# A change to a kernel

A Trainium2 kernel in Tile. Each change is traced through the code before it is run; then its result is given, and at the end why.

## The inputs

From the reference program:

~~~python
kernel_name = 'mk_conv_attn_hybrid_d4_conv_nchw256_e68af1'
~~~

The reference program's inputs, by name, type and shape:

~~~text
x: float32 [4, 256, 32, 32]
L0_conv_norm_g: float32 [256]
L0_conv_norm_b: float32 [256]
L0_conv_in_w: float32 [772, 256]
L0_conv_conv_w: float32 [512, 4]
L0_conv_conv_b: float32 [512]
L0_conv_dt_bias: float32 [4]
L0_conv_A_log: float32 [4]
L0_conv_Dp: float32 [4]
L0_conv_rms_w: float32 [256]
L0_conv_out_w: float32 [256, 256]
L0_conv_se1_w: float32 [64, 256]
L0_conv_se1_b: float32 [64]
L0_conv_se2_w: float32 [256, 64]
L0_conv_se2_b: float32 [256]
L1_conv_g_w: float32 [1, 256]
L1_conv_g_b: float32 [1]
L1_conv_theta_w: float32 [1, 256]
L1_conv_theta_b: float32 [1]
L1_conv_phi_w: float32 [1, 256]
L1_conv_phi_b: float32 [1]
L1_conv_w_w: float32 [256, 1]
L1_conv_w_b: float32 [256]
L1_conv_bn_gamma: float32 [256]
L1_conv_bn_beta: float32 [256]
L2_attn_Wq: float32 [256, 256]
L2_attn_bq: float32 [256]
L2_attn_Wk: float32 [256, 256]
L2_attn_bk: float32 [256]
L2_attn_Wv: float32 [256, 256]
L2_attn_bv: float32 [256]
L2_ffn_Wg: float32 [256, 8]
L2_ffn_bg: float32 [8]
L2_ffn_W1: float32 [8, 256, 1024]
L2_ffn_b1: float32 [8, 1024]
L2_ffn_W2: float32 [8, 1024, 256]
L2_ffn_b2: float32 [8, 256]
L3_attn_W_qk: float32 [2, 256, 256]
L3_attn_b_qk: float32 [2, 256]
L3_attn_W_v: float32 [256, 256]
L3_attn_b_v: float32 [256]
L3_attn_gamma: float32 [256]
L3_attn_beta: float32 [256]
L3_ffn_U_i: float32 [256, 256]
L3_ffn_V_i: float32 [256, 256]
L3_ffn_b_i: float32 [256]
L3_ffn_U_f: float32 [256, 256]
L3_ffn_V_f: float32 [256, 256]
L3_ffn_b_f: float32 [256]
L3_ffn_U_c: float32 [256, 256]
L3_ffn_V_c: float32 [256, 256]
L3_ffn_b_c: float32 [256]
L3_ffn_U_o: float32 [256, 256]
L3_ffn_V_o: float32 [256, 256]
L3_ffn_b_o: float32 [256]
~~~

## The kernel

This version passes the check below. Parts that the changes do not touch are left out, as marked.

~~~python
from contextlib import ExitStack
from types import SimpleNamespace
import concourse.bass as bass
import concourse.tile as tile
from concourse import mybir
from concourse._compat import with_exitstack
from concourse.masks import make_identity, make_lower_triangular, make_upper_triangular
F32 = mybir.dt.float32
BF16 = mybir.dt.bfloat16
I32 = mybir.dt.int32
AF = mybir.ActivationFunctionType
ALU = mybir.AluOpType
AX = mybir.AxisListType
PSUM = bass.MemoryType.PSUM
DRAM = bass.MemoryType.DRAM
P = 128
B = 4
L = 1024
T = B * L
D = 256
C = D // P
W = 512
NBLK = T // W
BPI = L // W
NT = T // P
TPI = L // P
TPB = W // P
EPS = 1e-5
NH = 4
HD = 64
NXBC = 4
DCONV = 4
NSE = 64
E = 8
HID = 1024
NHC = HID // P
TW = 256
SUB = TW // P
NE = NT - TPI
EARLY = (2 * NE * P - E * (TW - 1)) // TW
TILES = (2 * T + E * (TW - 1)) // TW - EARLY
FIRM = 2 * T // TW + E // 2 - EARLY
G = 16
AWAY = 1024.0
NMOE = C * HID + NHC * D + NHC + D
NG = 3
NJ = 4
SG = 8
COLS = {
# ... lines 50 to 53 left out
ROWS = {
# ... lines 55 to 57 left out
NCOL = sum(COLS.values())
NROW = sum(ROWS.values())
IN_ORDER = {
    mybir.EngineType.PE, mybir.EngineType.DVE, mybir.EngineType.Activation, mybir.EngineType.Pool
}
NW = {"w_l0": 260 + 512 + 256 + 64, "w_l2": 768 + 8, "w_l3": 768, "w_u": 768, "w_v": 768}
ZDT = D + NH
def _bc(ap, axis, n):
    a = ap.unsqueeze(axis)
    shape = list(a.shape)
    shape[axis] = n
    return a.to_broadcast(shape)
def _setup(s):
    nc = s.nc
    cols = s.const.tile([P, NCOL], F32, name="cols")
    nc.scalar.dma_start(cols, s.d["cols"])
    rows = s.const.tile([P, NROW], F32, name="rows")
    nc.scalar.dma_start(rows, s.d["rows"].to_broadcast([P, NROW]))
    s.col, s.row = {}, {}
    for held, sizes, src in ((s.col, COLS, cols), (s.row, ROWS, rows)):
        at = 0
# ... lines 79 to 81 left out
    s.ident = s.const.tile([P, P], F32, name="ident")
    make_identity(nc, s.ident)
    s.upper = s.const.tile([P, P], F32, name="upper")
    make_upper_triangular(nc, s.upper, diag=True)
    s.lower = s.const.tile([P, P], F32, name="lower")
    make_lower_triangular(nc, s.lower, diag=False)
    s.ones = s.const.tile([P, P], F32, name="ones")
    nc.vector.memset(s.ones, 1.0)
    s.rank = s.const.tile([P, E], F32, name="rank")
    for e in range(E):
        nc.vector.memset(s.rank[:, e : e + 1], float(E - e))
    s.power = s.const.tile([P, TPI], F32, name="power")
    nc.vector.memset(s.power, -0.5)
    s.xn = s.dram.tile([T + P, D + 2], F32, name="xn")
    s.xn_early = s.dram.tile([NE * P, D + 2], F32, name="xn_early")
    s.acc = s.dram.tile([T + P, D], F32, name="acc")
    zero = s.const.tile([P, D + 2], F32, name="zero")
# ... lines 99 to 101 left out
def _weights(s, name):
    w = s.wpool.tile([P, C, NW[name]], F32, name=name, tag="w")
    s.nc.scalar.dma_start(w, s.d[name].rearrange("(k p) n -> p k n", p=P))
    return w
def _moments(s, pool, src, n):
    nc = s.nc
    mv = pool.tile([P, n, 2], F32, name=f"mv{n}", bufs=3)
    for j in range(n):
        stats = pool.tile([P, nc.vector.BN_STATS_DIM], F32, name="stats", bufs=4)
        nc.vector.bn_stats(stats, src(j))
        nc.vector.bn_aggr(mv[:, j, :], stats)
    return mv
def _normalise(s, pool, dst, src, mv):
    _scaled(s, dst, src, mv, _rstd(s, pool, mv))
def _rstd(s, pool, mv):
    n = mv.shape[1]
    rstd = pool.tile([P, n], F32, name=f"rstd{n}", bufs=3)
    s.nc.gpsimd.tensor_scalar_add(rstd, mv[:, :, 1], EPS)
    s.nc.gpsimd.tensor_tensor(rstd, rstd, s.power[:, :n], ALU.pow)
    return rstd
def _scaled(s, dst, src, mv, rstd):
    for j in range(dst.shape[1]):
        s.nc.vector.tensor_scalar(
            dst[:, j, :], src[:, j, :], mv[:, j, 0:1], rstd[:, j : j + 1],
            ALU.subtract, ALU.mult,
        )
def _turn(s, p, src, k):
    for j in range(src.shape[1]):
        s.nc.tensor.transpose(p[:, j, :], src[:, j, bass.ts(k, P)], s.ident)
def _layer0_and_1(s):
    nc, tc = s.nc, s.tc
    off = DCONV - 1
    with ExitStack() as ctx:
        keep = ctx.enter_context(tc.tile_pool(name="l0_keep", bufs=1))
        w = keep.tile([P, C, NW["w_l0"]], F32, name="w_l0")
        nc.scalar.dma_start(w, s.d["w_l0"].rearrange("(k p) n -> p k n", p=P))
        se2 = keep.tile([NSE, D], F32, name="se2")
        nc.scalar.dma_start(se2, s.d["w_se2"])
        wide = keep.tile([P, 5, D], F32, name="wide")
# ... lines 141 to 143 left out
        v = SimpleNamespace(
# ... lines 145 to 147 left out
            of_x=keep.tile([P, NT, C, 3], F32, name="of_x"),
            of_y=keep.tile([P, NT, 3], F32, name="of_y"),
            xbc=[keep.tile([P, NXBC, off + L], F32, name=f"xbc{b}") for b in range(B)],
            zs=[keep.tile([P, TPI, D], F32, name=f"zs{b}") for b in range(B)],
            dtr=keep.tile([P, NT, NH], F32, name="dtr"),
            ss=keep.tile([P, NT], F32, name="ss"),
# ... lines 154 to 162 left out
        with ExitStack() as body:
            pools = SimpleNamespace(
                scan=body.enter_context(tc.tile_pool(name="ssm", bufs=2)),
                out=body.enter_context(tc.tile_pool(name="out", bufs=2)),
                ps=body.enter_context(tc.tile_pool(name="ssm_ps", bufs=2, space=PSUM)),
# ... lines 168 to 174 left out
def _project(s, v, keep):
    nc, tc = s.nc, s.tc
    off = DCONV - 1
    with ExitStack() as ctx:
        one = ctx.enter_context(tc.tile_pool(name="proj_one", bufs=1))
        pool = ctx.enter_context(tc.tile_pool(name="proj", bufs=2))
        ps = ctx.enter_context(tc.tile_pool(name="proj_ps", bufs=3, space=PSUM))
        turner = one.tile([P, C, 3 + P], F32, name="turner")
# ... lines 183 to 186 left out
        held = {}
        def load(i):
            b, t0 = divmod(i * W, L)
            x = pool.tile([P, C, W], F32, name="x", bufs=3)
            for k in range(C):
                nc.sync.dma_start(x[:, k, :], s.d["x"][b, k * P : (k + 1) * P, t0 : t0 + W])
            for j in range(TPB):
                n = i * TPB + j
                p = ps.tile([P, C, 3 + P], F32, name="p_x", bufs=2)
# ... lines 196 to 203 left out
            un = pool.tile([P, TPB, D], F32, name="un")
# ... lines 205 to 207 left out
        def turn(i):
            u = pool.tile([P, C, W], F32, name="u")
            for k in range(C):
                p = ps.tile([P, W], F32, name="p_w", bufs=4)
                _turn(s, p.rearrange("p (j t) -> p j t", t=P), held[i], k)
                nc.scalar.activation(
                    u[:, k, :], p, AF.Identity,
                    bias=s.col["norm_b"][:, k : k + 1], scale=s.col["norm_g"][:, k : k + 1],
                )
            held[i] = u
        def project(i):
            u = held.pop(i)
            b, t0 = divmod(i * W, L)
            for j in range(TPB):
                n = t0 // P + j
                p = ps.tile([P, ZDT], F32, name="p_z", bufs=2)
# ... lines 224 to 229 left out
            for m in range(NXBC):
                p = ps.tile([P, W], F32, name="p_w", bufs=4)
# ... lines 232 to 236 left out
        def convolve(b):
            for m in range(NXBC):
                x = v.xbc[b][:, m, :]
                acc = pool.tile([P, L], F32, name="acc")
# ... lines 241 to 263 left out
def _decays(s, keep, pool, ps, dtr):
    nc, tc = s.nc, s.tc
    shape = [P, NT, NH]
    dt = keep.tile(shape, F32, name="dt")
    a = keep.tile(shape, F32, name="a")
    head = keep.tile(shape, F32, name="head")
    total = keep.tile(shape, F32, name="total")
    tail = keep.tile(shape, F32, name="tail")
    e = pool.tile(shape, F32, name="e", bufs=1)
    nc.vector.scalar_tensor_tensor(e, dtr, -1.0, dtr, ALU.mult, ALU.max)
    nc.scalar.activation(e, e, AF.Exp, scale=-1.0)
    e1 = pool.tile(shape, F32, name="e1", bufs=1)
    nc.vector.tensor_scalar_add(e1, e, 1.0)
    num = pool.tile(shape, F32, name="num", bufs=1)
    nc.scalar.activation(num, e1, AF.Ln)
    none = pool.tile(shape, F32, name="none", bufs=1)
    nc.vector.tensor_single_scalar(none, e1, 1.0, ALU.is_equal)
    nc.vector.tensor_add(num, num, none)
    den = pool.tile(shape, F32, name="den", bufs=1)
# ... lines 283 to 287 left out
    na = pool.tile([P, NH], F32, name="na")
# ... lines 289 to 291 left out
    for mat, dst in ((s.upper, head), (s.ones, total), (s.lower, tail)):
        p = ps.tile([P, ZDT], F32, name="p_z", bufs=2)[:, : NT * NH]
# ... lines 294 to 297 left out
def _scan(s, v, pools, b):
    nc, pool, ps = s.nc, pools.scan, pools.ps
    (a, head), xbc, zs = v.decay, v.xbc[b], v.zs[b]
    off = DCONV - 1
    state = pool.tile([P, NH, HD], F32, name="state")
    for c in range(TPI):
# ... lines 304 to 306 left out
        ptr = ps.tile([P, 4, P], F32, name="ptr")
# ... lines 308 to 310 left out
        xb = pool.tile([P, 3, P], F32, name="xb")
        nc.scalar.copy(xb, ptr[:, :3, :])
        gm = pool.tile([P, P], F32, name="gm")
        nc.vector.tensor_mul(gm, ptr[:, 3, :], s.upper)
        xh = xb[:, :2, :].rearrange("p c (h d) -> p (c h) d", d=HD)
        au = pool.tile([P, NH, P], F32, name="au")
        for h in range(NH):
            nc.scalar.mul(au[:, h, :], s.upper, a[:, n, h : h + 1])
        pd = ps.tile([P, NH, P], F32, name="pd", bufs=1)
        nc.tensor.matmul(pd, s.lower, au, start=True, stop=True)
        m_h = pool.tile([P, NH, P], F32, name="m_h")
        nc.scalar.activation(m_h, pd, AF.Exp)
        nc.vector.tensor_mul(m_h, m_h, _bc(gm, 1, NH))
        xdt = pool.tile([P, NH, HD], F32, name="xdt")
        nc.gpsimd.tensor_mul(xdt, xh, _bc(v.dt[:, n, :], 2, HD))
        py = ps.tile([P, NH, HD], F32, name="py", bufs=1)
        for h in range(NH):
            nc.tensor.matmul(py[:, h, :], m_h[:, h, :], xdt[:, h, :], start=True, stop=True)
        y = pool.tile([P, NH, HD], F32, name="y")
        nc.gpsimd.tensor_mul(y, xh, _bc(s.row["Dp"], 2, HD))
        nc.vector.tensor_add(y, y, py)
        xw = pool.tile([P, NH, HD], F32, name="xw")
        nc.gpsimd.tensor_mul(xw, xh, _bc(v.tail[:, n, :], 2, HD))
        pst = ps.tile([P, 2, NH, HD], F32, name="pst")
        if c > 0:
            nc.tensor.matmul(pst[:, 0], cT, state, start=True, stop=True)
            y_in = pool.tile([P, NH, HD], F32, name="y_in")
# ... lines 338 to 347 left out
        sq = pool.tile([P, D], F32, name="sq")
        nc.scalar.activation(sq, zs[:, c, :], AF.Square, accum_out=v.ss[:, n : n + 1])
def _out(s, v, pools, b):
    nc, pool, ps = s.nc, pools.out, pools.ps
    def small(*shape):
        return ps.tile([P, W], F32, name="p_o")[: shape[0], : shape[1]]
    rstd = pool.tile([P, TPI], F32, name="rstd")
    nc.gpsimd.tensor_scalar(rstd, v.ss[:, bass.ts(b, TPI)], 1.0 / D, EPS, ALU.mult, ALU.add)
    nc.gpsimd.tensor_tensor(rstd, rstd, s.power, ALU.pow)
    yT = pool.tile([P, C, L], F32, name="yT", bufs=1)
    part = pool.tile([P, C, BPI], F32, name="part")
    for i in range(BPI):
        diag = pool.tile([P, TPB, P], F32, name="diag")
# ... lines 361 to 373 left out
    pooled = pool.tile([P, C], F32, name="pooled")
# ... lines 375 to 382 left out
    mean = pool.tile([P, C], F32, name="mean")
# ... lines 384 to 387 left out
    hdn = pool.tile([NSE, P], F32, name="hdn")
# ... lines 389 to 391 left out
    att = pool.tile([P, D], F32, name="att")
# ... lines 393 to 395 left out
    w = pool.tile([P, C, D + 3], F32, name="w_att")
    nc.vector.tensor_mul(w[:, :, :D], v.w_out, _bc(att, 1, C))
    for k in range(C):
        for j in range(3):
            junk = pool.tile([P, D], F32, name="junk")
# ... lines 401 to 413 left out
def _layer1(s, v):
    nc, tc = s.nc, s.tc
    with ExitStack() as ctx:
        pool = ctx.enter_context(tc.tile_pool(name="l1", bufs=1))
        ps = ctx.enter_context(tc.tile_pool(name="l1_ps", bufs=1, space=PSUM))
        def new(name, *shape):
            return pool.tile([P, *shape], F32, name=name)
# ... lines 421 to 434 left out
        dots = ps.tile([P, B], F32, name="dots")
        nc.tensor.matmul(dots, s.ones, dot, start=True, stop=True)
        y = s.l1_y = s.const.tile([P, NT], F32, name="l1_y")
# ... lines 438 to 442 left out
        def total(name, values):
            p = ps.tile([P, 1], F32, name=name)
            nc.tensor.matmul(p, s.ones, values, start=True, stop=True)
            mean = new(f"{name}_mean", 1)
            nc.vector.tensor_scalar_mul(mean, p, 1.0 / T)
            return mean
# ... lines 449 to 460 left out
        p = ps.tile([P, D], F32, name="p_row")
# ... lines 462 to 465 left out
        s.l1_row = s.const.tile([P, D], F32, name="l1_row")
        nc.vector.tensor_copy(s.l1_row, p)
def _layer2_attention(s):
# ... lines 469 to 474 left out
    mine = own.enter_context(tc.tile_pool(name="choice", bufs=2))
    one = own.enter_context(tc.tile_pool(name="choice_ps", bufs=1, space=PSUM))
    with ExitStack() as ctx:
        keep = ctx.enter_context(tc.tile_pool(name="l2_keep", bufs=1))
        pool = ctx.enter_context(tc.tile_pool(name="l2", bufs=2))
        ps = ctx.enter_context(tc.tile_pool(name="l2_ps", bufs=2, space=PSUM))
        def wide():
            return ps.tile([P, W], F32, name="p_w", bufs=3)
        def slim():
            return wide()[:, :D]
        def single():
            return one.tile([P, W], F32, name="p_one")
        m_qk = keep.tile([P, C, D], F32, name="m_qk")
        b_qk = keep.tile([P, C], F32, name="b_qk")
# ... lines 489 to 502 left out
        def front(b):
            v = SimpleNamespace(
                u=pool.tile([P, C, L], F32, name="u"), q=pool.tile([P, C, L], F32, name="q"),
                v=pool.tile([P, TPI, D], F32, name="v"),
            )
            un = {}
            def norm(i, parts=1):
                n = b * TPI + i * TPB
                un[i] = pool.tile([P, TPB, D], F32, name="un")
# ... lines 512 to 522 left out
            def turn(i):
                for k in range(C):
                    p = wide()
                    _turn(s, p.rearrange("p (j t) -> p j t", t=P), un[i], k)
                    dst = v.u[:, k, bass.ts(i, W)]
                    if k % 2:
                        nc.vector.tensor_copy(dst, p)
                    else:
                        nc.scalar.copy(dst, p)
            def query(i):
                for m in range(C):
                    p = wide()
                    for k in range(C):
                        nc.tensor.matmul(
                            p, m_qk[:, k, bass.ts(m, P)], v.u[:, k, bass.ts(i, W)],
                            start=k == 0, stop=k == C - 1,
                        )
                    nc.scalar.activation(
                        v.q[:, m, bass.ts(i, W)], p, AF.Identity, bias=b_qk[:, m : m + 1]
                    )
            def value(i):
                for n in range(i * TPB, (i + 1) * TPB):
                    p = slim()
                    for k in range(C):
                        nc.tensor.matmul(
                            p, v.u[:, k, bass.ts(n, P)], wv[:, k, :],
                            start=k == 0, stop=k == C - 1,
                        )
                    nc.vector.tensor_add(v.v[:, n, :], p, s.row["bv"])
# ... lines 552 to 556 left out
        def give(first, last, pool=mine, wide=wide):
            lg = pool.tile([P, TPB, E], F32, name="lg")
            xn = pool.tile([P, TPB, D + 2], F32, name="xn")
            xnT = pool.tile([P, C, W], F32, name="xnT", bufs=1)
            def slim():
                return wide()[:, :D]
            held = {}
            def moments(lo, hi):
                mine = s.rows[:, lo:hi, :]
                nc.sync.dma_start(s.acc[lo * P : hi * P, :].rearrange("(j p) d -> p j d", p=P), mine)
                mv = _moments(s, pool, lambda j: mine[:, j, :], hi - lo)
                held[lo] = mv, _rstd(s, pool, mv)
            def scaled(lo, hi):
                _scaled(s, xn[:, lo - first : hi - first, :D], s.rows[:, lo:hi, :], *held[lo])
            def norm(lo, hi):
                moments(lo, hi)
                scaled(lo, hi)
            def turn(lo, hi):
                for k in range(C):
                    p = wide()[:, : (hi - lo) * P]
                    _turn(
                        s, p.rearrange("p (j t) -> p j t", t=P),
                        xn[:, lo - first : hi - first, :D], k,
                    )
                    nc.scalar.copy(xnT[:, k, (lo - first) * P : (hi - first) * P], p)
            def logits(lo, hi):
                at = slice(lo - first, hi - first)
                p = slim()[:, : TPB * E].rearrange("p (j e) -> p j e", e=E)
                for j in range(lo - first, hi - first):
                    for k in range(C):
                        nc.tensor.matmul(
                            p[:, j, :], xnT[:, k, bass.ts(j, P)], w_gate[:, k, :],
                            start=k == 0, stop=k == C - 1,
                        )
                nc.vector.tensor_add(lg[:, at, :], p[:, at, :], _bc(s.row["bg"], 1, hi - lo))
            def choose():
                _choose(s, pool, lg, xn[:, :, D:], s.plan.picks[:, first:last])
                for held in (s.xn, s.xn_early)[: 2 if last <= NE else 1]:
                    nc.sync.dma_start(
                        held[first * P : last * P, :].rearrange("(j p) d -> p j d", p=P), xn
                    )
            def rank():
                both = _both(s, pool, first, last)
                _before(s, both, first, last)
                _left(s, _rank(s, pool, both, slim(), first, last), first, last)
# ... lines 602 to 606 left out
        def scores(g):
            b, j = divmod(g, TPI)
            v = images[b]
            p = ps.tile([P, BPI, W], F32, name="p_s")
# ... lines 611 to 616 left out
            top = pool.tile([P, 1], F32, name="top", bufs=4)
            nc.vector.tensor_reduce(top, p, AX.XY, ALU.max)
            nc.vector.tensor_scalar_mul(top, top, -scale)
            pr = pool.tile([P, L], F32, name="pr")
            total = pool.tile([P, 1], F32, name="total", bufs=4)
# ... lines 622 to 627 left out
        def turned(pr):
            prT = pool.tile([P, TPI, P], F32, name="prT")
            for h in range(BPI):
                p = wide()
                for m in range(TPB):
                    nc.tensor.transpose(
                        p[:, bass.ts(m, P)], pr[:, bass.ts(h * TPB + m, P)], s.ident
                    )
                dst = prT[:, h * TPB : (h + 1) * TPB, :].rearrange("p n t -> p (n t)")
                if h % 2:
                    nc.scalar.copy(dst, p)
                else:
                    nc.vector.tensor_copy(dst, p)
            return prT
        def product(g, prT, total):
            p = slim()
            for n in range(TPI):
                nc.tensor.matmul(
                    p, prT[:, n, :], images[g // TPI].v[:, n, :], start=n == 0, stop=n == TPI - 1
                )
            nc.vector.scalar_tensor_tensor(
                s.rows[:, g, :], p, total, s.rows[:, g, :], ALU.mult, ALU.add
            )
# ... lines 651 to 654 left out
        now, before = scores(0), None
        aside, given = [], []
# ... lines 657 to 681 left out
def _layer2_experts(s, beside):
    nc, tc, v = s.nc, s.tc, s.plan
    with ExitStack() as ctx:
        pool = ctx.enter_context(tc.tile_pool(name="moe", bufs=2))
        ps = ctx.enter_context(tc.tile_pool(name="moe_ps", bufs=2, space=PSUM))
        s.fetch.pools.append(pool)
        def aside(k):
            if k == 0:
                p = ps.tile([P, 2, TILES * SUB], F32, name="p_t", bufs=1)
                _table(s, pool, p, v.late)
            if k == EARLY // 2:
                beside()
# ... lines 694 to 702 left out
def _choose(s, pool, lg, gate, picks):
# ... lines 704 to 706 left out
    for i in range(2):
        pick = picks[:, :, i, :]
        top = pool.tile([P, TPB], F32, name=f"top{i}")
# ... lines 710 to 712 left out
        first = pool.tile([P, TPB], F32, name=f"first{i}")
# ... lines 714 to 723 left out
def _both(s, pool, first, last):
    v = s.plan
    both = pool.tile([P, TPB, E], F32, name="both")
    s.nc.vector.tensor_add(both, v.picks[:, first:last, 0, :], v.picks[:, first:last, 1, :])
    return both
def _before(s, both, first, last):
    v = s.plan
    for n in range(first + 1, last + 1):
        s.nc.vector.tensor_add(v.before[:, n, :], v.before[:, n - 1, :], both[:, n - 1 - first, :])
def _tile_weights(s, tab):
    nc, v = s.nc, s.plan
    n = tab.tiles
    past = v.past[:, :n, :]
    nc.vector.tensor_tensor(past, _bc(tab.end, 1, n), _bc(v.by_tile[:, :n], 2, E), ALU.is_le)
    expert = v.expert[:, :n]
    nc.vector.tensor_reduce(expert, past, AX.X, ALU.add)
    nc.vector.tensor_scalar_min(expert, expert, float(E - 1))
    nc.vector.scalar_tensor_tensor(
        tab.weights, expert, float(P), v.slot.to_broadcast([P, n]), ALU.mult, ALU.add
    )
def _of_picks(s, pool, name, values, n):
    nc, v = s.nc, s.plan
    small = pool.tile([P, E], BF16, name=f"{name}_e")
    nc.vector.tensor_copy(small, values)
    mine = pool.tile([P, 2 * n, E], BF16, name="mine", bufs=1)
    nc.vector.tensor_mul(
        mine, v.picks[:, :n].rearrange("p n i e -> p (n i) e"), _bc(small, 1, 2 * n)
    )
    which = pool.tile([P, 2 * n], F32, name=name, bufs=1)
    nc.vector.tensor_reduce(which, mine, AX.X, ALU.add)
    return which
def _plan_early(s, pool, slim):
# ... lines 756 to 770 left out
    stop = pool.tile([P, E], F32, name="stop")
# ... lines 772 to 799 left out
def _rank(s, pool, both, p, first, last):
# ... lines 801 to 805 left out
    own = pool.tile([P, TPB, 2, E], F32, name="own")
# ... lines 807 to 809 left out
    number = pool.tile([P, TPB, 2], F32, name="number")
    nc.vector.tensor_reduce(number, own, AX.X, ALU.add)
    whole = pool.tile([P, TPB, 2], I32, name="whole")
    nc.vector.tensor_scalar_add(whole, number, -1.0)
    bits = pool.tile([P, TPB, 2], I32, name="bits")
# ... lines 815 to 817 left out
    lane = pool.tile([P, TPB, 2], F32, name="lane")
    nc.vector.scalar_tensor_tensor(lane, half, -float(P), number, ALU.mult, ALU.add)
    return lane
def _left(s, lane, first, last):
    for n in range(first, last):
        for i in range(2):
            s.nc.vector.tensor_scalar(
                s.plan.left[:, n, i, :], s.plan.lanes, lane[:, n - first, i : i + 1], 1.0 - 2 * i,
                ALU.is_equal, ALU.mult,
            )
def _iota(s, pool, name, n, step, base=0, by_part=0, dtype=F32):
    v = pool.tile([P, n], dtype, name=name)
    s.nc.gpsimd.iota(
        v, pattern=[[step, n]], base=base, channel_multiplier=by_part,
        allow_small_or_imprecise_dtypes=True,
    )
    return v
def _table(s, pool, p_t, tab):
# ... lines 836 to 841 left out
    for g in range(2 * n // G):
        at = bass.ts(g, G)
        own = pool.tile([P, G, h], BF16, name="own")
# ... lines 845 to 847 left out
        right = pool.tile([P, G, 2, h], BF16, name="right")
# ... lines 849 to 858 left out
    at = pool.tile([P, 2, h], F32, name="at", bufs=1)
    nc.scalar.activation(at, p_t, AF.Abs)
    none = pool.tile([P, h], F32, name="none", bufs=1)
    nc.vector.tensor_scalar(none, at[:, 0, :], 0.0, v.spare, ALU.is_equal, ALU.mult)
    nc.vector.tensor_add(none, none, at[:, 0, :])
    row = pool.tile([P, h], F32, name="row", bufs=1)
# ... lines 865 to 868 left out
def _plan_constants(s, pool):
    nc = s.nc
    v = s.plan = SimpleNamespace()
    v.picks = pool.tile([P, NT, 2, E], BF16, name="picks")
    v.half = pool.tile([P, NT, 2], F32, name="half")
    v.left = pool.tile([P, NT, 2, P], BF16, name="left")
    v.before = pool.tile([P, NT + 1, E], F32, name="before")
# ... lines 876 to 878 left out
    ):
        setattr(v, name, pool.tile([P, *shape], F32, name=name))
    v.used = pool.tile([P, 1], I32, name="used")
    for name, tokens, tiles in (("early", NE, EARLY), ("late", NT, TILES)):
# ... lines 883 to 886 left out
        ):
            setattr(tab, key, pool.tile([P, *shape], dtype, name=f"{name}_{key}"))
# ... lines 889 to 894 left out
    v.slot = _iota(s, pool, "slot", 1, 0, by_part=1)
    v.slot1 = _iota(s, pool, "slot1", 1, 0, base=1, by_part=1)
    v.spare = _iota(s, pool, "spare", 1, 0, base=T + 1, by_part=1)
    v.tile_of = pool.tile([P, 2 * NT], BF16, name="tile_of")
# ... lines 899 to 902 left out
def _fetch(s, pool):
    nc = s.nc
    f = s.fetch = SimpleNamespace(pools=[pool], held=[], got=[], asked=0)
    def at(v, n):
        return bass.IndirectOffsetOnAxis(v[:, n : n + 1], 0)
    def weights(tab, i):
        k = f.asked % 3
        wt = f.pools[k // 2].tile([P, NMOE], F32, name=f"wt{k}", bufs=1)
        nc.gpsimd.indirect_dma_start(
            out=wt, out_offset=None, in_=s.d["moe"], in_offset=at(tab.weights, i)
        )
        f.asked += 1
        f.held.append(wt)
    def rows(tab, i):
        got = []
        for j in range(SUB):
            r = pool.tile([P, D + 2], F32, name=f"r{j}", bufs=4)
            nc.gpsimd.indirect_dma_start(
                out=r, out_offset=None, in_=tab.xn, in_offset=at(tab.rows, i * SUB + j)
            )
            got.append(r)
        f.got.append(got)
    f.weights, f.rows, f.at = weights, rows, at
def _fetch_first(s, tiles):
    s.fetch.rows(*tiles[0])
    s.fetch.weights(*tiles[0])
    for tile in tiles[1:3]:
        s.fetch.rows(*tile)
    s.fetch.weights(*tiles[1])
def _expert_tiles(s, pool, ps, tiles, aside=None):
    nc, tc, f = s.nc, s.tc, s.fetch
    def turn(rows):
        p_x = ps.tile([P, C, TW], F32, name="p_x", bufs=1)
        for j in range(SUB):
            for k in range(C):
                nc.tensor.transpose(
                    p_x[:, k, bass.ts(j, P)], rows[j][:, bass.ts(k, P)], s.ident
                )
        xT = pool.tile([P, C, TW], F32, name="xT")
        nc.vector.tensor_copy(xT, p_x)
        return xT
    xT = turn(f.got[0])
    for i, (tab, number) in enumerate(tiles):
        wt, mine = f.held.pop(0), f.got.pop(0)
# ... lines 947 to 956 left out
        hT = pool.tile([P, NHC, TW], F32, name="hT")
        for m in range(NHC):
            ph = ps.tile([P, TW], F32, name="ph")
# ... lines 960 to 966 left out
        for j in range(SUB):
            n = number * SUB + j
            po = ps.tile([P, D], F32, name="po")
# ... lines 970 to 973 left out
            gate = pool.tile([P, 3], F32, name="gate", bufs=4)
# ... lines 975 to 980 left out
            y = pool.tile([P, D], F32, name="y", bufs=4)
# ... lines 982 to 987 left out
def _layer3_attention(s):
# ... lines 989 to 991 left out
    with ExitStack() as ctx:
        u, a, lam, b_q = s.u, s.a, s.lam, s.b_q
        keep = ctx.enter_context(tc.tile_pool(name="l3_keep", bufs=1))
        wqT = keep.tile([P, C, D], F32, name="w_q")
        nc.scalar.dma_start(wqT, s.d["w_q"].rearrange("(k p) n -> p k n", p=P))
        bn = keep.tile([P, C, B, nc.vector.BN_STATS_DIM], F32, name="bn_stats")
        for k in range(C):
            nc.gpsimd.tensor_scalar_mul(b_q[:, k, :], s.ones, s.col["b_q"][:, k : k + 1])
        with ExitStack() as body:
            pool = body.enter_context(tc.tile_pool(name="l3", bufs=2))
            ps = body.enter_context(tc.tile_pool(name="l3_ps", bufs=2, space=PSUM))
            def front(b):
                un = pool.tile([P, TPI, D], F32, name="un")
                mine = s.rows[:, b * TPI : (b + 1) * TPI, :]
                for i in range(BPI):
# ... lines 1007 to 1011 left out
                    for k in range(C):
                        p = ps.tile([P, W], F32, name="p_w")
# ... lines 1014 to 1019 left out
                key = pool.tile([P, C, L], F32, name="key")
                total = pool.tile([P, C], F32, name="total")
                for m in range(C):
                    p = ps.tile([P, BPI, W], F32, name="p_k")
# ... lines 1024 to 1030 left out
                    top = pool.tile([P, 1], F32, name="top", bufs=4)
                    nc.vector.tensor_reduce(top, p, AX.XY, ALU.max, negate=True)
                    nc.scalar.activation(
                        key[:, m, :], p.rearrange("p i w -> p (i w)"), AF.Exp, bias=top,
                        accum_out=total[:, m : m + 1],
                    )
                nc.vector.reciprocal(total, total)
                return b, un, key, total
            def back(b, un, key, total):
                kt = pool.tile([P, TPI, D], F32, name="kt")
                for n in range(0, TPI, 2):
                    p = ps.tile([P, W], F32, name="p_w")
                    for i in range(2):
                        for m in range(C):
                            nc.tensor.transpose(
                                p[:, bass.ts(2 * i + m, P)], key[:, m, bass.ts(n + i, P)], s.ident
                            )
                    dst = kt[:, n : n + 2, :].rearrange("p n d -> p (n d)")
# ... lines 1049 to 1052 left out
                ut = pool.tile([P, C, D], F32, name="ut")
                for m in range(C):
                    p = ps.tile([P, D], F32, name="p_d")
                    for n in range(TPI):
                        nc.tensor.matmul(
                            p, un[:, n, bass.ts(m, P)], kt[:, n, :],
                            start=n == 0, stop=n == TPI - 1,
                        )
                    nc.scalar.copy(ut[:, m, :], p)
                for m in range(C):
                    p = ps.tile([P, D], F32, name="p_d")
# ... lines 1064 to 1071 left out
            p = ps.tile([P, W], F32, name="p_w")
            for _ in range(4):
                nc.tensor.matmul(p[:, :D], s.ident, s.rows[:, 0, :], start=True, stop=True)
            held = front(0)
            for b in range(B):
# ... lines 1077 to 1079 left out
        pool = ctx.enter_context(tc.tile_pool(name="l3_bn", bufs=2))
        ps = ctx.enter_context(tc.tile_pool(name="l3_bn_ps", bufs=2, space=PSUM))
        with tc.manual_schedule(engines=IN_ORDER):
            _layer3_first(s, pool, ps, bn, wq, wqT)
def _layer3_first(s, pool, ps, bn, wq, wqT):
    nc = s.nc
    u, a, lam, b_q = s.u, s.a, s.lam, s.b_q
    q = pool.tile([P, C, B, P], F32, name="q", bufs=1)
    for m in range(C):
        p = ps.tile([P, W], F32, name="p_w")
        for k in range(C):
            nc.tensor.matmul(
                p.rearrange("p (b t) -> p b t", b=B), wqT[:, k, bass.ts(m, P)],
# ... lines 1093 to 1095 left out
        nc.scalar.activation(
            q[:, m].rearrange("p b t -> p (b t)"), p, AF.Identity,
            bias=s.col["b_q"][:, m : m + 1],
        )
    p = ps.tile([P, W], F32, name="p_w")
    for _ in range(3):
        nc.tensor.matmul(p, s.ident, u[:, 0, :W], start=True, stop=True)
    mv = pool.tile([P, C, 2], F32, name="bn_mv", bufs=1)
    for m in range(C):
        nc.vector.bn_aggr(mv[:, m, :], bn[:, m].rearrange("p b d -> p (b d)"))
    scale = pool.tile([P, C], F32, name="bn_scale", bufs=1)
    nc.gpsimd.tensor_scalar_add(scale, mv[:, :, 1], EPS)
    nc.gpsimd.tensor_tensor(scale, scale, s.power[:, :C], ALU.pow)
    nc.gpsimd.tensor_mul(scale, scale, s.col["gamma"])
    def matrices(b, ms):
        def mm(p):
            for i, m in enumerate(ms):
                for k in range(C):
                    nc.tensor.matmul(
                        p[:, bass.ts(i, D)], wq[:, k, bass.ts(m, P)], lam[:, k, b, :],
                        start=k == 0, stop=k == C - 1,
                    )
        def out(p):
            nc.scalar.copy(
                a[:, ms[0] : ms[-1] + 1, b, :],
                p[:, : len(ms) * D].rearrange("p (m d) -> p m d", d=D),
            )
        return mm, out
    def bias(b):
        def mm(p):
            for k in range(C):
                nc.tensor.matmul(
                    p[:, :D], b_q[:, k, :], lam[:, k, b, :], start=k == 0, stop=k == C - 1
                )
        def out(p):
            nc.scalar.copy(s.bias[:, b, :], p[:, :D])
        return mm, out
    mine = s.rows.rearrange("p (b i) d -> p i b d", b=B)[:, 0]
    p_u = [ps.tile([P, 2, D], F32, name="p_u") for _ in range(B // 2)]
    moments = pool.tile([P, B, 2], F32, name="first_mv", bufs=1)
    un = pool.tile([P, B, D], F32, name="un", bufs=1)
    p_t = []
    between = [matrices(b, [m]) for b in range(B - 1) for m in range(C)]
    def other():
        mm, out = between.pop(0)
        p = ps.tile([P, D], F32, name="p_d")
        mm(p)
        out(p)
    def scaled(b):
        for m in range(C):
            v = lam[:, m, b, :]
            nc.vector.tensor_scalar(
                v, v, mv[:, m, 0:1], scale[:, m : m + 1], ALU.subtract, ALU.mult
            )
            nc.scalar.activation(v, v, AF.Identity, bias=s.col["beta"][:, m : m + 1])
    def added(b):
        nc.vector.tensor_add(mine[:, b, :], mine[:, b, :], p_u[b // 2][:, b % 2, :])
        stats = pool.tile([P, nc.vector.BN_STATS_DIM], F32, name="stats", bufs=4)
        nc.vector.bn_stats(stats, mine[:, b, :])
        nc.vector.bn_aggr(moments[:, b, :], stats)
    def normalised(first, last):
        at = slice(first, last)
        _normalise(s, pool, un[:, at, :], mine[:, at, :], moments[:, at, :])
    def turned(first, last):
        for k in range(C):
            for b in range(first, last):
                nc.tensor.transpose(p_t[k][:, bass.ts(b, P)], un[:, b, bass.ts(k, P)], s.ident)
    for b in range(B):
        scaled(b)
        for k in range(C):
# ... lines 1166 to 1169 left out
        if b < B - 1:
            other()
        if b > 0:
            added(b - 1)
    normalised(0, B // 2)
    added(B - 1)
    normalised(B // 2, B)
    other()
    other()
    p_t += [ps.tile([P, W], F32, name="p_w") for _ in range(C)]
    turned(0, B // 2)
    other()
    turned(B // 2, B)
    for k in range(C):
        dst = s.u3_first[:, k, :].rearrange("p (g b t) -> p b g t", b=B, t=SG)
        src = p_t[k].rearrange("p (b g t) -> p b g t", b=B, t=SG)
        if k % 2:
            nc.vector.tensor_copy(dst, src)
        else:
            nc.scalar.copy(dst, src)
    s.rest = [matrices(B - 1, list(range(C)))] + [bias(b) for b in range(B)]
def _lstm_constants(s, pool):
    nc = s.nc
    s.w_u, s.w_v = (pool.tile([P, C, NW[n]], F32, name=n) for n in ("w_u", "w_v"))
    for n, w in (("w_u", s.w_u), ("w_v", s.w_v)):
        nc.scalar.dma_start(w, s.d[n].rearrange("(k p) n -> p k n", p=P))
    for v in (s.w_u, s.w_v, s.row["b_lstm"].unsqueeze(1)):
        io = v.rearrange("p k (j g q) -> p (k j) g q", j=NJ, g=NG)[:, :, 1:, :]
        nc.vector.tensor_scalar_mul(io, io, 0.5)
    nc.vector.tensor_scalar_mul(s.w_v, s.w_v, 0.5)
    Q = NG * C * 32
    s.gate_bias = pool.tile([P, Q], F32, name="gate_bias")
    for j in range(NJ):
        at = slice(32 * j, 32 * (j + 1))
        nc.scalar.copy(s.gate_bias[at, :], s.row["b_lstm"][at, j * Q : (j + 1) * Q])
    s.top = pool.tile([P, P], F32, name="top_row")
    nc.vector.tensor_copy(s.top, s.ident[:, 0:1].to_broadcast([P, P]))
    s.pick = pool.tile([P, SG, NJ, 32], F32, name="pick")
    nc.gpsimd.memset(s.pick, 0.0)
    for t in range(SG):
        nc.vector.tensor_copy(
            s.pick[:, t, :, :B],
            s.ident.rearrange("p (j b t) -> p j b t", j=NJ, t=SG)[:, :, :, t],
        )
def _layer3_lstm(s):
    nc, tc = s.nc, s.tc
    w_u, w_v, bias, pick = s.w_u, s.w_v, s.gate_bias, s.pick
    S = C * B
    Q = NG * C * 32
    with ExitStack() as ctx:
        hp = ctx.enter_context(tc.tile_pool(name="lstm_h", bufs=1))
        pool = ctx.enter_context(tc.tile_pool(name="lstm", bufs=3))
        ps = ctx.enter_context(tc.tile_pool(name="lstm_ps", bufs=1, space=PSUM))
        hs = hp.tile([P, L, S], F32, name="hs")
        hv = hs.rearrange("p l (c b) -> p l c b", b=B)
        parts = [slice(g * C * 32, (g + 1) * C * 32) for g in range(NG)]
        pre = [
            [ps.tile([P, W], F32, name=f"pre{i}{g}")[:, : C * 32] for g in range(NG)]
            for i in range(2)
        ]
        tri = [hp.tile([P, 52], F32, name=f"tri{i}") for i in range(2)]
# ... lines 1231 to 1234 left out
        def aside():
            return ps.tile([P, W], F32, name="p_a")
        u3 = {0: s.u3_first}
        def applied(i):
            u3[i] = pool.tile([P, C, W], F32, name="u3", bufs=2)
            by_group = u3[i].rearrange("p c (g b t) -> p c b g t", b=B, t=SG)
            steps = []
            for b in range(B):
                n = b * TPI + i
                v = SimpleNamespace()
                def product(h, k, b=b, n=n, v=v):
                    if h == 0 and k == 0:
                        v.p = ps.tile([P, W], F32, name="p_u")[:, :D]
                        v.mv = pool.tile([P, 2], F32, name="mv")
                        v.stats = pool.tile([P, C, nc.vector.BN_STATS_DIM], F32, name="stats")
                    nc.tensor.matmul(
                        v.p[:, bass.ts(h, P)], s.u[:, k, bass.ts(n, P)] if k < C else s.top,
                        s.a[:, k, b, bass.ts(h, P)] if k < C else s.bias[:, b, bass.ts(h, P)],
                        start=k == 0, stop=k == C,
                    )
                def add(h, n=n, v=v):
                    mine = s.rows[:, n, bass.ts(h, P)]
                    nc.vector.tensor_add(mine, mine, v.p[:, bass.ts(h, P)])
                def stats(h, n=n, v=v):
                    nc.vector.bn_stats(v.stats[:, h, :], s.rows[:, n, bass.ts(h, P)])
                def moments(v=v):
                    nc.vector.bn_aggr(v.mv, v.stats.rearrange("p h d -> p (h d)"))
                    v.rstd = pool.tile([P, 1], F32, name="rstd")
                    nc.gpsimd.tensor_scalar_add(v.rstd, v.mv[:, 1:2], EPS)
                    nc.gpsimd.tensor_tensor(v.rstd, v.rstd, s.power[:, :1], ALU.pow)
                    nc.gpsimd.tensor_mul(v.mv[:, 0:1], v.mv[:, 0:1], v.rstd)
                    nc.gpsimd.tensor_scalar_mul(v.mv[:, 0:1], v.mv[:, 0:1], -1.0)
                def norm(n=n, v=v):
                    v.un = pool.tile([P, D], F32, name="un")
                    nc.scalar.activation(
                        v.un, s.rows[:, n, :], AF.Identity, bias=v.mv[:, 0:1], scale=v.rstd
                    )
                def turn(k, v=v):
                    v.t = aside()[:, :P]
                    nc.tensor.transpose(v.t, v.un[:, bass.ts(k, P)], s.ident)
                def out(k, b=b, v=v):
                    nc.scalar.copy(
                        by_group[:, k, b], v.t.rearrange("p (g t) -> p g t", t=SG)
                    )
                f = lambda g, *a: lambda: g(*a)
                steps += [(f(product, h, k), None, None) for h in range(2) for k in range(C + 1)]
                steps += [(None, None, f(g, h)) for g in (add, stats) for h in range(2)]
                steps += [(None, None, moments), (None, norm, None)]
                steps += [(f(turn, k), f(out, k), None) for k in range(C)]
            return steps
        xg = {}
        def inputs(i, now=False):
            xg[i] = pool.tile([P, Q], F32, name="xg", bufs=4)
            p = aside()[:, :Q]
            def mm(k):
                for j in range(NJ):
                    nc.tensor.matmul(
                        p[32 * j : 32 * (j + 1), :],
                        u3[i * SG // P][:, k, bass.ts(i % (P // SG), 32)],
                        w_u[:, k, j * Q : (j + 1) * Q], start=k == 0, stop=k == C - 1,
                    )
            def out():
                nc.scalar.copy(xg[i], p)
                nc.gpsimd.tensor_add(xg[i], xg[i], bias)
            if now:
                for k in range(C):
                    mm(k)
                nc.vector.tensor_add(xg[i], p, bias)
            return mm, out
        def residual(i):
            held = {}
            part = pool.tile([P, C, B, P], F32, name="part", bufs=2)
            def mm(c, b):
                held[c, b] = aside()[:, :P]
                nc.tensor.transpose(
                    held[c, b], s.rows[:, b * TPI + i, bass.ts(c, P)], s.ident
                )
            def out(c, b):
                nc.scalar.copy(part[:, c, b, :], held[c, b])
            def store(c, b, last):
                dst, h = part[:, c, b, :], hv[:, bass.ts(i, P), c, b]
                if last:
                    nc.vector.scalar_tensor_tensor(dst, h, 0.5, dst, ALU.mult, ALU.add)
                else:
                    half = pool.tile([P, P], F32, name="half")
                    nc.gpsimd.tensor_scalar_mul(half, h, 0.5)
                    nc.gpsimd.tensor_add(dst, dst, half)
                nc.sync.dma_start(s.out[b, c * P : (c + 1) * P, bass.ts(i, P)], part[:, c, b, :])
            return mm, out, store
        def inject(t):
            i, r = divmod(t, SG)
            for p, v in zip(pre[t % 2], parts):
                nc.tensor.matmul(
                    p, pick[:, r].rearrange("p j r -> p (j r)"), xg[i][:, v],
                    start=True, stop=t == 0,
                )
        ctx.enter_context(
            tc.manual_schedule(engines=IN_ORDER - {mybir.EngineType.Pool})
        )
        inputs(0, now=True)
        inject(0)
        def begun():
            held = {}
            def first():
                held["mm"], held["out"] = inputs(1)
                held["mm"](0)
            steps = [(first, None, None), (lambda: held["mm"](1), lambda: held["out"](), None)]
            for mm, out in s.rest[1:]:
                def product(mm=mm, out=out):
                    held["p"] = aside()
                    mm(held["p"])
                steps.append((product, lambda out=out: out(held["p"]), None))
            return steps
        stores = []
        for t in range(L):
            i, r = divmod(t, SG)
            if t % P == 0:
                mm_x, out_x, store_x = residual(t // P)
                ahead = applied(t // P + 1) if t // P + 1 < TPI else []
                if t == 0:
                    ahead = begun() + ahead
            mm = out = late = None
            if t == 0:
                p = aside()
                mm, out = lambda: s.rest[0][0](p), lambda: s.rest[0][1](p)
            elif i + 2 < L // SG and r in (1, 2):
                if r == 1:
                    mm_g, out_g = inputs(i + 2)
                mm = lambda: mm_g(r - 1)
                out = out_g if r == 2 else None
            elif t % 16 == 5:
                c, b = divmod(t % P // 16, B)
                mm, out = lambda: mm_x(c, b), lambda: out_x(c, b)
            elif ahead:
                mm, out, late = ahead.pop(0)
            z = tri[t % 2]
            if t > 0:
# ... lines 1372 to 1379 left out
            if t + 1 < L:
                inject(t + 1)
            if mm:
                mm()
            col = pool.tile([P, 2 * C, 32], F32, name="col")
            for g in range(2):
                nc.vector.transpose(
                    col[:, g * C : (g + 1) * C, :].rearrange("p n r -> p (n r)"), pre[t % 2][g]
                )
            nc.scalar.activation(
                z[:, 2:50].rearrange("p (g q) -> p g q", g=2)[:, :, ::3].rearrange(
                    "p g (k b) -> p (g k) b", k=C
                ),
                col[:, :, :B], AF.Tanh,
            )
            row = pool.tile([P, C * 32], F32, name="row")
            nc.scalar.activation(row, pre[t % 2][2], AF.Tanh)
            scan = pool.tile([P, 3 * S], F32, name="scan")
# ... lines 1398 to 1401 left out
            tc_ = pool.tile([P, S], F32, name="tc_")
# ... lines 1403 to 1405 left out
            gate = pool.tile([P, C, 32], F32, name="gate")
# ... lines 1407 to 1418 left out
            if t % P == P - 1:
                stores = [(store_x, c, b) for c in range(C) for b in range(B)]
            if stores and (t % 8 == 0 or t + 1 == L):
                for f, c, b in stores if t + 1 == L else [stores.pop(0)]:
                    f(c, b, t + 1 == L)
@with_exitstack
def conv_attn_hybrid_kernel(ctx: ExitStack, tc: tile.TileContext, d: dict, out: bass.AP):
    s = SimpleNamespace(tc=tc, nc=tc.nc, d=d, out=out)
    s.const = ctx.enter_context(tc.tile_pool(name="const", bufs=1))
    s.dram = ctx.enter_context(tc.tile_pool(name="dram", bufs=1, space=DRAM))
    rows = ExitStack()
    pool = rows.enter_context(tc.tile_pool(name="rows", bufs=1, side="right"))
    s.rows = pool.tile([P, NT, D], F32, name="rows")
    _setup(s)
    _layer0_and_1(s)
    s.wpool = ctx.enter_context(tc.tile_pool(name="weights", bufs=1))
    with tc.tile_pool(name="plan", bufs=1) as plan, tc.tile_pool(name="moe_in", bufs=1) as first:
# ... lines 1436 to 1438 left out
        s.tiles = [(v.early, i) for i in range(EARLY)] + [(v.late, i) for i in range(FIRM)]
        _layer2_attention(s)
        rows.close()
        lstm = ctx.enter_context(tc.tile_pool(name="lstm_const", bufs=1, side="right"))
        _layer2_experts(s, lambda: _lstm_constants(s, lstm))
    pool = ctx.enter_context(tc.tile_pool(name="rows", bufs=1))
    s.rows = pool.tile([P, NT, D], F32, name="rows")
    first = [slice(n, n + TPB // 2) for n in range(0, TPI, TPB // 2)]
    for at in first + [slice(n, n + TPB) for n in range(TPI, NT, TPB)]:
# ... lines 1448 to 1451 left out
    with tc.tile_pool(name="l3_u", bufs=1) as pool:
        s.u = pool.tile([P, C, T], F32, name="u")
        s.a = pool.tile([P, C, B, D], F32, name="a")
        s.bias = pool.tile([P, B, D], F32, name="bias")
        s.lam = pool.tile([P, C, B, D], F32, name="lam")
        s.b_q = pool.tile([P, C, P], F32, name="b_q")
        s.u3_first = pool.tile([P, C, W], F32, name="u3_first")
# ... lines 1459 to 1471 left out
    def chunks(v):
        return v.reshape(-1, P).T
    def gates(name):
        v = np.stack([lstm[f"{name}_{g}"].reshape(-1, C, NJ, 32) for g in ("c", "i", "o")])
        return v.transpose(1, 3, 0, 2, 4).reshape(v.shape[1], -1)
# ... lines 1477 to 1520 left out
def kernel(**inputs):
# ... lines 1522 to 1525 left out
    for name, a in _layout(inputs).items():
        arrays[f"in_{name}_dram"] = a
        d[name] = nc.dram_tensor(
            f"in_{name}_dram", a.shape, mybir.dt.from_np(a.dtype), kind="ExternalInput"
        ).ap()
    out = nc.dram_tensor("out_0_dram", (B, D, L), F32, kind="ExternalOutput").ap()
# ... lines 1532 to 1536 left out
~~~

## The check

Each version is built for the chip and then run in the instruction-level simulator with its race detector on. The run must end, and the outputs must be finite and agree with the reference within bounds. A version can fail by a data race, a semaphore race, a deadlock, NaN or inf, wrong values, a read of memory that it has not written, or a refusal by the build. The simulator fills memory that was never written with NaN and refuses most reads of bytes that still belong to an earlier tile. Tile gives a tile its slot at its first write; tiles of one tag take their slots in the order in which the code first writes them, while other ready work may be reordered; a deadlock over slots is found when the kernel is built.

## Change 1, to the kernel above

~~~diff
--- before.py
+++ after.py
@@ -1085,21 +1085,17 @@
     nc = s.nc
     u, a, lam, b_q = s.u, s.a, s.lam, s.b_q
     q = pool.tile([P, C, B, P], F32, name="q", bufs=1)
+    p_q = [ps.tile([P, W], F32, name="p_w") for _ in range(C)]
     for m in range(C):
-        p = ps.tile([P, W], F32, name="p_w")
         for k in range(C):
             nc.tensor.matmul(
-                p.rearrange("p (b t) -> p b t", b=B), wqT[:, k, bass.ts(m, P)],
+                p_q[m].rearrange("p (b t) -> p b t", b=B), wqT[:, k, bass.ts(m, P)],
                 u[:, k, :].rearrange("p (b t) -> p b t", b=B)[:, :, :P],
                 start=k == 0, stop=k == C - 1,
             )
-        nc.scalar.activation(
-            q[:, m].rearrange("p b t -> p (b t)"), p, AF.Identity,
-            bias=s.col["b_q"][:, m : m + 1],
-        )
-    p = ps.tile([P, W], F32, name="p_w")
-    for _ in range(3):
-        nc.tensor.matmul(p, s.ident, u[:, 0, :W], start=True, stop=True)
+    nc.scalar.activation(
+        q[:, 0].rearrange("p b t -> p (b t)"), p_q[0], AF.Identity, bias=s.col["b_q"][:, 0:1]
+    )
     mv = pool.tile([P, C, 2], F32, name="bn_mv", bufs=1)
     for m in range(C):
         nc.vector.bn_aggr(mv[:, m, :], bn[:, m].rearrange("p b d -> p (b d)"))
@@ -1135,7 +1131,7 @@
     moments = pool.tile([P, B, 2], F32, name="first_mv", bufs=1)
     un = pool.tile([P, B, D], F32, name="un", bufs=1)
     p_t = []
-    between = [matrices(b, [m]) for b in range(B - 1) for m in range(C)]
+    between = [matrices(b, [m]) for b in range(B) for m in range(C)]
     def other():
         mm, out = between.pop(0)
         p = ps.tile([P, D], F32, name="p_d")
@@ -1162,23 +1158,29 @@
                 nc.tensor.transpose(p_t[k][:, bass.ts(b, P)], un[:, b, bass.ts(k, P)], s.ident)
     for b in range(B):
         scaled(b)
+        if b == 1:
+            nc.vector.tensor_scalar_add(
+                q[:, 1].rearrange("p b t -> p (b t)"), p_q[1], s.col["b_q"][:, 1:2]
+            )
+    for b in range(B):
         for k in range(C):
             nc.tensor.matmul(
                 p_u[b // 2][:, b % 2, :], q[:, k, b, :], lam[:, k, b, :],
                 start=k == 0, stop=k == C - 1,
             )
-        if b < B - 1:
-            other()
-        if b > 0:
-            added(b - 1)
-    normalised(0, B // 2)
-    added(B - 1)
+    added(0)
+    added(1)
+    rstd = _rstd(s, pool, moments[:, : B // 2, :])
+    added(2)
+    _scaled(s, un[:, : B // 2, :], mine[:, : B // 2, :], moments[:, : B // 2, :], rstd)
+    added(3)
     normalised(B // 2, B)
-    other()
-    other()
+    for _ in range(5):
+        other()
     p_t += [ps.tile([P, W], F32, name="p_w") for _ in range(C)]
     turned(0, B // 2)
-    other()
+    for _ in range(3):
+        other()
     turned(B // 2, B)
     for k in range(C):
         dst = s.u3_first[:, k, :].rearrange("p (g b t) -> p b g t", b=B, t=SG)
@@ -1187,7 +1189,7 @@
             nc.vector.tensor_copy(dst, src)
         else:
             nc.scalar.copy(dst, src)
-    s.rest = [matrices(B - 1, list(range(C)))] + [bias(b) for b in range(B)]
+    s.rest = [bias(b) for b in range(B)]
 def _lstm_constants(s, pool):
     nc = s.nc
     s.w_u, s.w_v = (pool.tile([P, C, NW[n]], F32, name=n) for n in ("w_u", "w_v"))
@@ -1339,7 +1341,7 @@
                 held["mm"], held["out"] = inputs(1)
                 held["mm"](0)
             steps = [(first, None, None), (lambda: held["mm"](1), lambda: held["out"](), None)]
-            for mm, out in s.rest[1:]:
+            for mm, out in s.rest:
                 def product(mm=mm, out=out):
                     held["p"] = aside()
                     mm(held["p"])
@@ -1355,8 +1357,7 @@
                     ahead = begun() + ahead
             mm = out = late = None
             if t == 0:
-                p = aside()
-                mm, out = lambda: s.rest[0][0](p), lambda: s.rest[0][1](p)
+                pass
             elif i + 2 < L // SG and r in (1, 2):
                 if r == 1:
                     mm_g, out_g = inputs(i + 2)
~~~

### Trace

1. The diff, hunk by hunk.
   - Hunk 1: `p_q` is a list of two `p_w` tiles. Both products go out before either is read, only half 0 is evacuated at once by ScalarE, and the warm-up tile with its three matmuls goes.
   - Hunk 2: `between` grows from `range(B - 1)` to `range(B)`, which is 8 entries.
   - Hunk 3: all four `scaled(b)` come first, with a VectorE add for `q[:, 1]` after `scaled(1)`. Then come four pairs of matmuls into `p_u`, then the adds. `_rstd` and `_scaled` are called apart, and the `other()` calls become 5 + 3.
   - Hunk 4: `s.rest` keeps only the four biases.
   - Hunks 5 and 6: `begun` walks all of `s.rest`, and `t == 0` does `pass`.

2. PSUM space. The pool `l3_bn_ps` has `bufs=2` and three tags: `p_w` [P, 512] fp32, `p_u` [P, 2, 256] fp32 and `p_d` [P, 256] fp32. Each pads to one 2 KiB bank, so 3 × 2 = 6 of 8 banks. No tag is added, and `p_q` uses the two slots `p_w` had. The total is unchanged.

3. Could the two `p_w` slots deadlock? First writes in order are `p_q[0]`, `p_q[1]`, `p_t[0]`, `p_t[1]`.
   - The warm-up tile that used to be third is gone, and nothing read it.
   - `p_t[0]` is first written in `turned(0, B // 2)` at k=0, and needs the release of `p_q[0]`. Its only reader is the ScalarE `nc.scalar.activation(q[:, 0]..., p_q[0], ...)`, issued before any `scaled`.
   - `p_t[1]` needs the release of `p_q[1]`, whose reader is the VectorE `tensor_scalar_add` after `scaled(1)`.
   - Both reads stand far ahead of the transposes in code order, and neither depends on a transpose. With the engines in code order, every wait points backwards, so there is no cycle.

4. Does TensorE get `q` written before it reads it? The matmuls read `q[:, k, b, :]` for k=0 and k=1.
   - Half 0 is written by ScalarE from `p_q[0]`, with bias `s.col["b_q"][:, 0:1]`.
   - Half 1 is written by VectorE from `p_q[1]` and `[:, 1:2]`.
   - Together they cover `[P, C, B, P]`, since `q[:, m]` is 4 × 128 = 512 columns, equal to W.
   - The add fires at b=1, inside the first loop; the matmuls are in the second loop. Tile draws the cross-engine edges, so every read has its writer.

5. Is the new VectorE operand legal? The input is one PSUM tensor, [P, 512] fp32; the scalar is a [P, 1] pointer in SBUF; the output is fp32 SBUF. The Trainium skill's PSUM page allows VectorE at most one tensor input from PSUM, and pointer scalars do not count. The value equals `Identity(p + bias)`. Legal, with the same mathematics.
   Its VectorE neighbours are `scaled(1)` before and `scaled(2)` after, which touch `lam`, a different tensor.

6. Accumulation in `p_u`. Two images share one bank: b=0 and b=1 in `p_u[0]`, b=2 and b=3 in `p_u[1]`.
   - For b=0, k=0 has `start=True` and k=1 completes the sum. Then b=1 starts with `start=True`, which clears the bits of the whole bank. Does that harm b=0? The skill's PSUM page says the clear touches bits, not data, and b=0 has no later matmul. The groups never interleave.
   - `added(0)` now comes after all eight matmuls in code, and reads `p_u[0][:, 0, :]` while TensorE may write `p_u[1]`. That is another bank, so a collision needs a write to `p_u[0]` in flight. The last write to `p_u[0]` is b=1, k=1, and Tile serialises same-bank pairs of two engines within one tensor. Closed by that.

7. `scaled(b)` moved ahead. For b = 0..3 and m = 0, 1, VectorE updates `lam[:, m, b, :]` in place, then ScalarE applies beta in place. `mv` and `scale` are written above. The eight pieces are disjoint, and each is scaled exactly once. All users of the scaled `lam` (the `p_u` matmuls, `matrices`, `bias`) follow in code and see final values.

8. The split normalisation.
   - `_rstd(s, pool, moments[:, : B // 2, :])` has `mv.shape[1]` = 2 and makes tile `rstd2` with `bufs=3`. `normalised(B // 2, B)` makes a second `rstd2`, so two live within three slots.
   - GpSimd reads moments 0 and 1, written by `added(0)` and `added(1)`. `added(2)` writes `moments[:, 2, :]`, which is disjoint.
   - `_scaled` then takes `un[:, :2]`, `mine[:, :2]`, the same moments and `rstd`, the argument order of its definition `(s, dst, src, mv, rstd)`. `added(3)` precedes `normalised(2, 4)`. Each `un` row is written before the `turned` that reads it.
   - `stats` has four slots, and `bn_aggr` consumes each at once.

9. Counting `other()`. `between` holds (0,0),(0,1),(1,0),…,(3,1), 8 entries. Calls are 5 before `turned(0, 2)` and 3 after: 8 pops, with the list empty at the end and no `IndexError`.
   Each call writes a `p_d` tile with two matmuls (k=0 start, k=1 stop), then ScalarE copies to `a[:, m : m + 1, b, :]` from `p[:, :D]`, viewed with m=1. The third call waits for the first copy, already issued in code. Images 0 to 3 of `a`, both halves, are covered, including b=3, which the removed first entry of `s.rest` used to make.

10. `turned(0, 2)` writes columns 0..255 of `p_t[0]` and `p_t[1]`; three `other()` calls follow on different banks; `turned(2, 4)` writes 256..511. The final copies read all 512 columns. No stale column remains.

11. The LSTM side.
   - `begun` formerly took `s.rest[1:]`, which was bias(0..3); now `s.rest` is exactly those four. Six steps either way.
   - At t=0, `mm = out = late = None` is set just above, and `pass` leaves them so. `if mm:` guards the product. The consumers of `out` and `late` lie in left-out lines, but the printed branch `out = out_g if r == 2 else None`, taken at r=1, already gives them None.
   - The `p` that was bound at t=0 has no other printed reader: `inputs` and `inject` bind their own.
   - `aside()` loses one tile of the single-slot tag `p_a`; the next writer simply follows `inputs(0, now=True)`.

12. Do the consumers of `a` and `bias` still come later? `applied(1)` reads `s.a[:, k, b]` and `s.bias[:, b]`. `a` is complete before the LSTM starts; the biases sit in `begun()` ahead of the `applied` steps, since `ahead = begun() + ahead`. `wq` is now last read inside `_layer3_first`, earlier than before, so its lifetime only shortens.

13. Weighing. The left-out lines inside `_layer3_first` are shown by the diff itself. The riskiest new access is the late VectorE read of `p_q[1]`, whose slot `p_t[1]` later takes; it is closed by its place before the `p_u` matmuls and the transposes. No slot cycle, missing writer, lost count or changed value was found, so the forecast is that the version passes.

Verdict before the run: it passes the check (chance of passing: 94 in 100).

### Result

The version passed the check. It also gave the right result on a Trainium2 chip.

## Why change 1 passed

A near version deadlocked:

~~~text
DeadlockException: Deadlock detected!
Tile p_a_9774 (needed by I-9802, InstMatmult from kernel.py::1293) is waiting for a slot of tag 'p_a' (without tag= or offset=, a tile's tag is its name) of pool 'lstm_ps' (bufs=1); all of that tag's slots are held by p_a_9754.
If the tiles on a line above must be live at the same time, raise bufs= for their tag or give some of them another tag.
  line 1531, in kernel: with tile.TileContext(nc) as tc:
~~~

From that version to this one:

~~~diff
--- before.py
+++ after.py
@@ -1357,5 +1357,7 @@
                     ahead = begun() + ahead
             mm = out = late = None
-            if i + 2 < L // SG and r in (1, 2):
+            if t == 0:
+                pass
+            elif i + 2 < L // SG and r in (1, 2):
                 if r == 1:
                     mm_g, out_g = inputs(i + 2)
~~~

The most fragile place is `if t == 0: pass`, because `p_a` has one slot in `lstm_ps` (`bufs=1`).

The near version lacks that guard. At t=0, `r in (1, 2)` and `t % 16 == 5` are false, so `elif ahead` pops `first` from `begun()`. It calls `inputs(1)` and `held["mm"](0)`, which opens a `p_a` tile whose second product and `out` wait for the next pop. At t=1, r is 1, so `inputs(2)` asks for another `p_a` tile and `mm_g(0)` writes it. The slot that `inputs(1)` holds can be freed only after the ScalarE read in `held["out"]()`, which needs `held["mm"](1)`; that product comes at t=3, behind `mm_g` in the fixed TensorE order of `tc.manual_schedule`. The message fits: a matmul needing `p_a_9774` waits while `p_a_9754` holds the only slot. Counted from the printed line marks and the diff, line 1293 is the `nc.tensor.matmul` in `mm` of `inputs`, so the waiting tile belongs to `inputs`; the walk above makes it that of `inputs(2)`, and the holder that of `inputs(1)`.

With the guard, `inputs(2)` runs and is evacuated at t=1 and t=2, and `begun()` starts its pair at t=3 and t=4. The residual at t=5 finds the slot evacuated, and `inject(8)`, issued at t=7, finds `xg[1]` written. The deciding rule, one live tile per slot, comes from the code's `bufs=1` and from the message.

The trace in hindsight. The trace closed `_layer3_first` properly: slots in step 3, the pointer scalar in step 5, eight pops in step 9. Step 11 holds the real risk but only touches it: it notes that `pass` leaves `mm`, `out` and `late` as None and says that the next writer "simply follows" `inputs(0, now=True)`. It never runs t=0 to t=5 through the branches, so it does not show that `pass` stops a two-step `p_a` product from straddling `inputs(2)`. The consumers of `out` and `late` are left out; the passing run settles that open doubt for the simulator, and the chip result shows the outputs right on a Trainium2 chip.

To carry over. When a change empties one branch of an `elif` chain that feeds a single-slot PSUM tag, run the first trips by hand and check that no multi-step product popped there stays open when the next branch writes the same tag.
